# A change to a kernel

A Trainium2 kernel in raw Bass. Each change is traced through the code before it is run; then its result is given, and at the end why.

## The inputs

From the reference program:

~~~python
kernel_name = 'mk_flamingo_gated_d2_seqx_r4_308b7f'
~~~

The reference program's inputs, by name, type and shape:

~~~text
x: float32 [4, 512, 512]
ctx_1024: float32 [4, 512, 256]
fside_BxSx2_0: float32 [4, 512, 2]
g_xattn: float32 [2]
g_ffn: float32 [2]
L0_xattn_in_proj_w: float32 [512, 256]
L0_xattn_conv_w: float32 [512, 1, 4]
L0_xattn_conv_b: float32 [512]
L0_xattn_x_proj_w: float32 [48, 512]
L0_xattn_dt_proj_w: float32 [512, 16]
L0_xattn_dt_proj_b: float32 [512]
L0_xattn_A_log: float32 [512, 16]
L0_xattn_D: float32 [512]
L0_ffn_gate_w: float32 [512, 16]
L0_ffn_expert_bias: float32 [16]
L0_ffn_shared_gate_w: float32 [512, 256]
L0_ffn_shared_up_w: float32 [512, 256]
L0_ffn_shared_down_w: float32 [256, 512]
L0_ffn_experts_gate_up: float32 [16, 512, 512]
L0_ffn_experts_down: float32 [16, 256, 512]
L1_xattn_Wq: float32 [512, 512]
L1_xattn_Wkv: float32 [256, 1024]
L1_xattn_Wout: float32 [512, 512]
L1_xattn_bout: float32 [512]
L1_ffn_w1: float32 [2048, 512]
L1_ffn_w2: float32 [512, 2048]
~~~

## The kernel

This version passes the check below. Parts that the changes do not touch are left out, as marked.

~~~python
from contextlib import ExitStack
import math
import numpy as np
import concourse.bass as bass
from concourse import mybir
F32 = mybir.dt.float32
BF16 = mybir.dt.bfloat16
I32 = mybir.dt.int32
U32 = mybir.dt.uint32
U8 = mybir.dt.uint8
ALU = mybir.AluOpType
ACT = mybir.ActivationFunctionType
AX = mybir.AxisListType
P = 128
B, L, D = 4, 512, 512
# ... lines 16 to 19 left out
KD = D // P
# ... lines 21 to 23 left out
R = 16
# ... lines 25 to 28 left out
def mamba(nc, x_sb, ident, identb, tg, a, c_dram, xg_dram, zeros, s_zero, lead):
# ... lines 30 to 41 left out
    with ExitStack() as ctx:
        def sb(name, shape, dt=F32):
            return ctx.enter_context(nc.sbuf_tensor("m_" + name, shape, dt))
        def sem(name):
            return ctx.enter_context(nc.semaphore("m_" + name))
# ... lines 47 to 78 left out
        py = [ctx.enter_context(nc.psum_tensor(f"m_y{i}", [P, L], F32)) for i in range(E4)]
# ... lines 80 to 143 left out
        def _(sp):
# ... lines 145 to 154 left out
            sp.dma_start(tg[:, 0:2], a["g_xattn"].partition_broadcast(P)).then_inc(s_wld, 16)
            sp.dma_start(tg[:, 2:4], a["g_ffn"].partition_broadcast(P)).then_inc(s_wld, 16)
# ... lines 157 to 162 left out
            def load_c(N):
# ... lines 164 to 166 left out
                for i in range(2):
                    sp.dma_start(C2[64 * i:64 * i + 64, N % RC],
                                 c_dram[p:p + 1, 2 * q + i, :].partition_broadcast(64)).then_inc(s_c[N % RC], 16)
# ... lines 170 to 670 left out
F = 256
KF = F // P
ST = 2 * NT + NE - 1
RING = 4
# ... lines 675 to 678 left out
KB = 3
def moe(nc, x_sb, lead, ident, tg, a, xg_dram, yg_dram, s_zero, early, s_early, attn, s_tab, slot, wk, tab_dram, qk_dram, yo, s_yst, s_pos, s_sct, s_kst):
    with ExitStack() as ctx:
        def sb(name, shape, dt=F32):
            return ctx.enter_context(nc.sbuf_tensor("e_" + name, shape, dt))
        def sem(name):
            return ctx.enter_context(nc.semaphore("e_" + name))
# ... lines 686 to 698 left out
        w1 = sb("w1", [P, RING, KD, 2 * F])
# ... lines 700 to 723 left out
        over = sb("over", [P, ST + 1, NE])
# ... lines 725 to 798 left out
        def _(sp):
# ... lines 800 to 803 left out
            sp.dma_start(bias[:], a["ex_bias"].partition_broadcast(P)).then_inc(s_w, 16)
            sp.dma_start(iota[:], a["iota"].partition_broadcast(P)).then_inc(s_w, 16)
            sp.dma_start(ws2[:], a["sh_down"].rearrange("(k p) e -> p k e", p=P)).then_inc(s_ws[2], 16)
            def load_expert(e, r):
                sp.dma_start(w1[:, r], a["ex_gu"][bass.ds(e, 1)].rearrange("o (k p) f -> p (o k) f", p=P))\
# ... lines 809 to 831 left out
        def _(pool):
# ... lines 833 to 864 left out
            for q in range(HALF):
                pool.dma_start(tab[q * HD:(q + 1) * HD], tab_dram[:, q, :].partition_broadcast(HD)).then_inc(s_tab, 16)
# ... lines 867 to 990 left out
        def _(dve):
# ... lines 992 to 1053 left out
            step = [0]
            def done(ins):
                step[0] += 1
                ins.then_inc(s_r, 1)
                dve.wait_ge(s_r, step[0])
# ... lines 1059 to 1156 left out
        def _(pe):
# ... lines 1158 to 1261 left out
            def routed_up(j, par, e):
                pe.wait_ge(s_wr, e + 1)
                pe.wait_ge(s_xtc, NT + j + 1)
                up(j, lambda k: xgT[:, par, k],
                   lambda k: w1[:, bass.ds(e % RING, 1), k].rearrange("p o f -> p (o f)"), par)
# ... lines 1267 to 1271 left out
            def step(i, m, before, e, last=False):
# ... lines 1273 to 1277 left out
            def pair(i, last=False):
                before, e1 = expert(i * 2), expert(i * 2 + 1)
                step(i, 1, before, e1)
                e2 = expert(i * 2 + 2)
                step(i, 2, e1, e2, last)
# ... lines 1283 to 1326 left out
ITEMS = 2 * B
def attention(nc, x_sb, ident, identb, a, early, s_early, s_tab, slot, wk_route, yg_dram, qk_dram, v_dram, m_dram,
              attn, w1, s_last, ring, bo, g_out, s_bo, s_wo, s_yst, s_ks):
# ... lines 1330 to 1332 left out
    RP, RV = 4, 3
    LATE = 2 * (B - KB)
    with ExitStack() as ctx:
        def sb(name, shape, dt=F32):
            return ctx.enter_context(nc.sbuf_tensor("a_" + name, shape, dt))
        def sem(name):
            return ctx.enter_context(nc.semaphore("a_" + name))
# ... lines 1340 to 1367 left out
        weights = w1[:].rearrange("p k e -> p (k e)")
# ... lines 1369 to 1408 left out
        s_ps = [sem(f"parts_stored{i}") for i in range(RP)]
# ... lines 1410 to 1431 left out
            at = [n for n in range(16) if KEYS[n] == KEYS[j]]
            return at[at.index(j) - 1]
        turn_at = STEP.index("m0")
        after_turn = [n for n in range(16) if KEYS[n] == 0 and
                      [x for x, s in enumerate(STEP) if s[0] == "k"][n] > turn_at][0]
        def no(i, r):
            return i * RG + r
        def after(i, r, k):
            return not isinstance(i, int) or no(i, r) >= k
        def run(eng, step, once=None):
            for r in range(RG):
                step(0, r)
            if once:
                once()
            with eng.Fori(1, NG // RG - 1) as i:
                for r in range(RG):
                    step(i, r)
            for r in range(RG):
                step(NG // RG - 1, r)
        def inside(i, r):
            return not isinstance(i, int) or 0 <= no(i, r) < NG
        @block.sync
        def _(sp):
            def store(n):
                sp.wait_ge(s_p3, n + 1)
                for c in range(2):
                    dst = qk_dram[0, n, :, c * HALF:(c + 1) * HALF].rearrange("a d h t -> (d h) a t")
                    sp.dma_start(dst, parts[n % RP][:, c]).then_inc(s_ps[n % RP], 16)
            def load_qk(i, r):
                g = no(i, r)
                if after(i, r, RG):
                    sp.wait_ge(s_t, 16 * (g - RG + 1))
                for m, (dst, runs) in enumerate(((qs, Q_RUNS), (ks, K_RUNS))):
                    for at, part, count in runs:
                        src = qk_dram[m, bass.ds(i + r // RG, 1), part:part + count]\
                            .rearrange("o a d h t -> (o a d) h t")
                        sp.dma_start(dst[at * HD:(at + count) * HD, r % RG], src[:, r % RG * G4:(r % RG + 1) * G4])\
                            .then_inc(s_ld[r % RG], 16)
            def load_v(i, r):
                g = no(i, r)
                if after(i, r, RG):
                    sp.wait_ge(s_pv, g - RG + 1)
                sp.dma_start(va[:, r % RG], v_dram[bass.ds(g, 1)].rearrange("o p k c -> p (o k) c"))\
                    .then_inc(s_lv[r % RG], 16)
            def maxima(i, r):
                g = no(i, r)
                sp.wait_ge(s_mc, g + 1)
                sp.dma_start(m_dram[bass.ds(g, 1)].rearrange("o r c -> (o r) c"), mT[:, r % 2]).then_inc(s_md, 16)
                sp.wait_ge(s_md, 16 * g + 16)
                sp.dma_start(qs[KR:KM, r % RG].rearrange("a h t -> a (h t)"),
                             m_dram[bass.ds(g, 1)].rearrange("o (a r) c -> (o a) (r c)", a=3))\
                    .then_inc(s_mq[r % RG], 16)
            def step(i, r):
                if not after(i, r, 1):
                    return
                if inside(i, r + 3):
                    load_qk(i, r + 3)
                if inside(i, r + 1):
                    load_v(i, r + 1)
                    maxima(i, r + 1)
            for b in range(B):
                sp.wait_ge(s_vc, TB * (b + 1))
                sp.dma_start(v_dram[b * 8:(b + 1) * 8].rearrange("g p k c -> p g (k c)"),
                             vout[:, b % RV].rearrange("p g k c -> p g (k c)")).then_inc(s_vs[b % RV], 16)
            store(0)
            sp.wait_ge(s_cmb, 3 * NT)
            sp.dma_start(ones_row, a["ones"]).then_inc(s_one, 16)
            sp.wait_ge(s_ps[0], 32)
            for r in range(RG):
                load_qk(0, r)
            for n in range(1, 5):
                store(n)
            maxima(0, 0)
            sp.wait_ge(s_xt, NT)
            sp.wait_ge(s_vs[0], 32)
            for r in range(1, RV):
                sp.wait_ge(s_vs[r], 16)
            load_v(0, 0)
            load_v(0, 1)
            store(5)
# ... lines 1512 to 1524 stand in the diff
        @block.gpsimd
        def _(pool):
            pool.wait_ge(s_yst[0], 16 * (ST - ST // 2))
            pool.wait_ge(s_yst[1], 16 * (ST // 2))
            def inverse_root(b):
                cols = slice(b * TB, (b + 1) * TB)
                pool.wait_ge(s_st, 2 * b + 2)
                pool.tensor_tensor(rstd[:, cols], rstd[:, cols], power[:], ALU.pow).then_inc(s_rs, 1)
            pool.memset(power[:], -0.5).then_inc(s_pw, 1)
            pool.wait_ge(s_pw, 1)
            for t in range(NT):
                if t >= GR:
                    pool.wait_ge(s_cmb, 3 * (t - GR + 1))
                for k in range(2):
                    pool.indirect_dma_start(ring[:, t % GR, k, :], None, yg_dram.rearrange("j p d -> (j p) d"),
                                            bass.IndirectOffsetOnAxis(ap=slot[:, k, t:t + 1], axis=0))\
                        .then_inc(s_gat[t % GR], 16)
                if t in (6, 10, 14):
                    inverse_root(t // TB - 1)
            def rest_1(n):
                pool.wait_ge(s_p1, n + 1)
                if n >= 2:
                    pool.wait_ge(s_p3, n - 1)
                pool.tensor_tensor(r1[n % 2], tc[n % 2], parts[n % RP][:, :, 0], ALU.subtract).then_inc(s_r1, 1)
            def part_3(n):
                pool.wait_ge(s_p2, n + 1)
                pool.tensor_tensor(parts[n % RP][:, :, 2], r1[n % 2], parts[n % RP][:, :, 1], ALU.subtract)\
                    .then_inc(s_p3, 1)
            def sums(n):
                r = n % 2
                pool.wait_ge(s_mu, 2 * n + 2)
                pool.tensor_tensor(tc[r][:, 0], tc[r][:, 0], zs[:, r, 1], ALU.subtract).then_inc(s_qr, 1)
                pool.tensor_tensor(tc[r][:, 1], tc[r][:, 1], zs[:, r, 0], ALU.add).then_inc(s_qr, 1)
            def key_rows(i):
                m, r = 2 * KB + i, i % 2
                b, x, z, out = m // 2, tc[r], zs[:, r], parts[i % RP]
                turn = [tab[:, s, b * L:(b + 1) * L].unsqueeze(1).broadcast_to([P, 2, L]) for s in range(2)]
                pool.wait_ge(s_kc, 2 * i + 2)
                pool.tensor_tensor(x, z, turn[0], ALU.mult).then_inc(s_kx, 1)
                pool.wait_ge(s_kx, 2 * i + 1)
                pool.tensor_tensor(z, z, turn[1], ALU.mult).then_inc(s_kx, 1)
                pool.wait_ge(s_kx, 2 * i + 2)
                pool.tensor_tensor(x[:, 0], x[:, 0], z[:, 1], ALU.subtract).then_inc(s_kr, 1)
                pool.tensor_tensor(x[:, 1], x[:, 1], z[:, 0], ALU.add).then_inc(s_kr, 1)
                pool.wait_ge(s_kr, 2 * i + 2)
                pool.wait_ge(s_ps[i % RP], 32 * ITEMS // RP)
                pool.tensor_copy(out[:, :, 0], x).then_inc(s_kp, 1)
                pool.wait_ge(s_kp, 4 * i + 1)
                pool.tensor_tensor(x, x, out[:, :, 0], ALU.subtract).then_inc(s_kp, 1)
                pool.wait_ge(s_kp, 4 * i + 2)
                pool.tensor_copy(out[:, :, 1], x).then_inc(s_kp, 1)
                pool.wait_ge(s_kp, 4 * i + 3)
                pool.tensor_tensor(out[:, :, 2], x, out[:, :, 1], ALU.subtract).then_inc(s_kp, 1)
                pool.wait_ge(s_kp, 4 * i + 4)
                for c in range(2):
                    dst = qk_dram[1, m, :, c * HALF:(c + 1) * HALF].rearrange("a d h t -> (d h) a t")
                    pool.dma_start(dst, out[:, c]).then_inc(s_ks, 16)
            sums(0)
            rest_1(0)
            sums(1)
            part_3(0)
            inverse_root(3)
            rest_1(1)
            part_3(1)
            sums(2)
            rest_1(2)
            for n in range(3, ITEMS - 1):
                sums(n)
                rest_1(n)
                part_3(n - 1)
            sums(ITEMS - 1)
            part_3(ITEMS - 2)
            rest_1(ITEMS - 1)
# ... lines 1598 to 1603 stand in the diff
            pool.wait_ge(s_xn, NT)
            for t in range(NT):
                pool.tensor_tensor(x_sb[:, t], x_sb[:, t], bo[:], ALU.add).then_inc(s_xb, 1)
        @block.scalar
        def _(act):
            def copy_v(t):
                b = t // TB
                act.wait_ge(s_vm, t + 1)
                if b >= RV:
                    act.wait_ge(s_vs[b % RV], 16 * (b // RV))
                dst = vout[:, b % RV, :, t % TB].rearrange("p g (h c) -> p g h c", h=G4)[:, :, :, 0:HD]
                act.activation(dst, pvm[:, t % 2].rearrange("p (g h d) -> p g h d", h=G4, d=HD), ACT.Copy).then_inc(s_vc, 1)
            def copy_turned(t):
                act.wait_ge(s_xt, t + 1)
                act.activation(xnT[:, :, t * P:(t + 1) * P], psc[0][:, t % 2].rearrange("p (k c) -> p k c", k=KD), ACT.Copy)\
                    .then_inc(s_xtc, 1)
            def normalise_x(t):
                if t % TB == 0:
                    act.wait_ge(s_inv, t // TB + 1)
                if t >= 2:
                    act.wait_ge(s_xt, t - 1)
                act.activation(xn[:, t % 2], x_sb[:, t], ACT.Identity, scale=rstd[:, t:t + 1], bias=nmr[:, t:t + 1])\
                    .then_inc(s_xn, 1)
            def normalise(b):
                for t in range(b * TB, (b + 1) * TB):
                    normalise_x(t)
                    if t > b * TB:
                        copy_turned(t - 1)
                copy_turned((b + 1) * TB - 1)
            def part_1(n):
                act.wait_ge(s_qr, 2 * n + 2)
                if n >= RP:
                    act.wait_ge(s_ps[n % RP], 32 * (n // RP))
                act.activation(parts[n % RP][:, :, 0], tc[n % 2], ACT.Copy).then_inc(s_p1, 1)
            def part_2(n):
                act.wait_ge(s_r1, n + 1)
                act.activation(parts[n % RP][:, :, 1], r1[n % 2], ACT.Copy).then_inc(s_p2, 1)
            def last_parts(done):
                if done == 4:
                    part_2(ITEMS - 1)
            def copy_key(i):
                r, c = i // 2 % 2, i % 2
                act.wait_ge(s_km, i + 1)
                act.wait_ge(s_qr, 2 * (ITEMS - 2 + r) + 2)
                act.activation(zs[:, r, c], pst[:, c], ACT.Copy).then_inc(s_kc, 1)
            def copy_max(i, r, bank=pmt):
                g = no(i, r)
                act.wait_ge(s_mt, g + 1)
                if after(i, r, 2):
                    act.wait_ge(s_md, 16 * (g - 1))
                act.activation(mT[:, r % 2], bank[0:3 * G4 * TB], ACT.Copy).then_inc(s_mc, 1)
            def exps(i, r, j):
                g = no(i, r)
                act.wait_ge(s_t, g * 16 + (j + 1))
                if j == 0 and after(i, r, 2):
                    act.wait_ge(s_pv, g - 1)
                act.activation(pr[r % 2][:, j // TB, j % TB], key_bank[KEYS[j]], ACT.Exp).then_inc(s_e, 1)
            def copy_values(i, r):
                g = no(i, r)
                act.wait_ge(s_pv, g + 1)
                if after(i, r, 2):
                    act.wait_ge(s_d, g - 1)
                act.activation(aT[:, r % 2], ppv, ACT.Copy).then_inc(s_pc, 1)
            def step(i, r):
                j = 0
                for what in STEP:
                    if what[0] == "k":
                        exps(i, r, j)
                        j += 1
                        if not after(i, r, 1):
                            last_parts(j)
                    if what[0] == "m" and after(i, r, 1) and inside(i, r + 1):
                        copy_max(i, r + 1)
                    if what == "c" and after(i, r, 1):
                        copy_values(i, r - 1)
            act.wait_ge(s_vone, 1)
            for t in range(12):
                copy_v(t)
            normalise_x(0)
            for t in range(12, NT):
# ... lines 1684 to 1697 left out
            for n in range(3, ITEMS - 1):
# ... lines 1699 to 1702 left out
            part_2(ITEMS - 2)
            copy_key(1)
            part_1(ITEMS - 1)
# ... lines 1706 to 1708 left out
            run(act, step)
            copy_values(NG // RG, -1)
        @block.vector
        def _(dve):
# ... lines 1713 to 1779 left out
            def step(i, r):
# ... lines 1781 to 1815 left out
            dve.wait_ge(s_mu, 2 * ITEMS)
            dve.memset(ppv, 0.0).then_inc(s_zero, 1)
            run(dve, step, lambda: dve.wait_ge(s_kr, 2 * LATE))
# ... lines 1819 to 1821 left out
        def _(pe):
# ... lines 1823 to 1868 left out
            def by_key(i, r, j):
# ... lines 1870 to 1872 left out
                if j == KEYS.index(2) and not after(i, r, 1):
                    pe.wait_ge(s_mu, 2 * ITEMS)
# ... lines 1875 to 1903 left out
            def step(i, r):
# ... lines 1905 to 1921 left out
            def key_block(i):
                f = (2 * KB + i // 2) % 2 * 2 + i % 2
                if i < 2:
                    pe.wait_ge(s_mu, 2 * ITEMS - 2)
# ... lines 1926 to 1974 left out
            pe.wait_ge(s_kc, 2 * LATE)
            run(pe, step)
# ... lines 1977 to 1979 left out
FF = 2048
KH = FF // P
QMAX, QMIN = 127.0, -128.0
def attention_out_and_ffn(nc, x_sb, ident, identb, tg, a, attn, early, w1, s_w, ring, s_wo, out):
    with ExitStack() as ctx:
        def sb(name, shape, dt=F32):
            return ctx.enter_context(nc.sbuf_tensor("f_" + name, shape, dt))
        def sem(name):
            return ctx.enter_context(nc.semaphore("f_" + name))
# ... lines 1989 to 2006 left out
        xn = w1[:].rearrange("p k (t d) -> p (k t) d", d=D)
# ... lines 2008 to 2063 left out
        def run(eng, step, lag):
            for i in range(STEPS):
                for r in range(2):
                    step(i, r)
            with eng.Fori(STEPS, NT // 2) as i:
                for r in range(2):
                    step(i, r)
            for i in range(NT // 2, NT // 2 + (lag + 1) // 2):
                for r in range(2):
                    step(i, r)
# ... lines 2074 to 2121 left out
        def _(act):
            weights = ((w1[:], w1q, s_w), (w2, w2q[:], s_w2))
# ... lines 2124 to 2158 left out
            def step(i, r):
# ... lines 2160 to 2175 left out
            run(act, step, 1)
# ... lines 2177 to 2180 left out
        def _(dve):
# ... lines 2182 to 2271 left out
            def step(i, r):
# ... lines 2273 to 2316 left out
            run(dve, step, LAG)
        @block.tensor
        def _(pe):
# ... lines 2320 to 2348 left out
            def step(i, r):
# ... lines 2350 to 2374 left out
            run(pe, step, LAG)
def build(nc, a, out):
# ... lines 2377 to 2381 left out
    qk_dram = dram("qk_dram", (2, 2 * B, 3, HD, HD, L), BF16)
# ... lines 2383 to 2385 left out
    with ExitStack() as ctx:
# ... lines 2387 to 2411 left out
        w1 = ctx.enter_context(nc.sbuf_tensor("w1_sb", [P, KD, FF], F32))
        ring = ctx.enter_context(nc.sbuf_tensor("ring_sb", [P, GR, 2, D], F32))
        bo = ctx.enter_context(nc.sbuf_tensor("bo_sb", [P, D], F32))
        s_last = ctx.enter_context(nc.semaphore("last_weights_loaded"))
        s_bo = ctx.enter_context(nc.semaphore("out_bias_loaded"))
        s_wo = ctx.enter_context(nc.semaphore("out_weights_loaded"))
        s_ks = ctx.enter_context(nc.semaphore("last_keys_stored"))
        attention(nc, x_sb, ident, identb, a, early, s_early, s_tab, slot, wk, yg_dram, qk_dram, v_dram, m_dram,
                  attn, w1, s_last, ring, bo, tg[:, 1:2], s_bo, s_wo, s_yst, s_ks)
        attention_out_and_ffn(nc, x_sb, ident, identb, tg[:, 1:4:2], a, attn, early, w1, s_last, ring, s_wo, out)
# ... lines 2422 to 2424 left out
def laid_out(z):
# ... lines 2426 to 2431 left out
    return {
# ... lines 2433 to 2456 left out
        "bo": z["L1_xattn_bout"],
        "w1T": z["L1_ffn_w1"].T,
# ... lines 2459 to 2482 left out
~~~

## The check

Each version is built for the chip and then run in the instruction-level simulator with its race detector on. The run must end, and the outputs must be finite and agree with the reference within bounds. A version can fail by a data race, a semaphore race, a deadlock, NaN or inf, wrong values, a read of memory that it has not written, or a refusal by the build. The simulator fills memory that was never written with NaN and refuses most reads of bytes that still belong to an earlier tile. The race detector takes semaphore waits and drains, with what follows from them, as order. Queue order serves between TensorE's matmuls and transposes, except in the row-tile case below; on another engine it does not order a compute instruction's write after an earlier compute instruction's read, whatever the distance. It also counts as data races, when nothing orders them, two engines on one PSUM bank and 32-partition quadrant, reads included; two matmuls from different row tiles of one tiling mode into one bank and quadrant; and two Pool instructions in which different Q7 cores both read or both write the same 16 partitions, the cores being counted from each operand's start partition. A wait on an engine's compute instruction covers its earlier compute instructions. Most reads of SBUF or PSUM bytes last written under another tensor's name are refused, padding included.

## Change 1, to the kernel above

~~~diff
--- before.py
+++ after.py
@@ -1512,13 +1512,7 @@
             maxima(0, 1)
             for n in range(ITEMS - 2, ITEMS):
                 store(n)
-            def last_weights():
-                for r in range(RP):
-                    sp.wait_ge(s_ps[r], 32 * ITEMS // RP)
-                sp.wait_ge(s_ks, 32 * LATE)
-                sp.dma_start(w1[:], a["w1T"].rearrange("(k p) e -> p k e", p=P)).then_inc(s_last, 16)
-                sp.dma_start(bo[:], a["bo"].partition_broadcast(P)).then_inc(s_bo, 16)
-            run(sp, step, last_weights)
+            run(sp, step, lambda: sp.wait_ge(s_ks, 32 * LATE))
             sp.wait_ge(s_t, 16 * (NG - 2))
             sp.dma_start(flat[:, half // 2:half // 2 + KD * D].rearrange("p (k e) -> p k e", k=KD),
                          a["wo"].rearrange("(k p) e -> p k e", p=P)).then_inc(s_wo, 16)
@@ -1598,6 +1592,11 @@
             part_3(ITEMS - 1)
             for i in range(LATE):
                 key_rows(i)
+            pool.dma_start(bo[:], a["bo"].partition_broadcast(P)).then_inc(s_bo, 16)
+            for r in range(RP):
+                pool.wait_ge(s_ps[r], 32 * ITEMS // RP)
+            pool.wait_ge(s_ks, 32 * LATE)
+            pool.dma_start(w1[:], a["w1T"].rearrange("(k p) e -> p k e", p=P)).then_inc(s_last, 16)
             pool.wait_ge(s_bo, 16)
             pool.tensor_scalar(bo[:], bo[:], g_out, None, ALU.mult).then_inc(s_bg, 1)
             pool.wait_ge(s_bg, 1)
~~~

### Trace

1. The diff, hunk by hunk.
   - Hunk 1, SP stream. `last_weights` goes away. With it go four waits `s_ps[r] >= 32 * ITEMS // RP`, the `w1` load on `s_last` and the `bo` load on `s_bo`. The wait `s_ks >= 32 * LATE` stays, as the `once` of `run`.
   - Hunk 2, Pool stream, after `key_rows`. The `bo` load is issued, then four `s_ps` waits, the `s_ks` wait, and the `w1` load. The old `s_bo` wait and the multiply on `bo` follow.

2. Constants. B = 4 gives ITEMS = 8 and KB = 3 gives LATE = 2. RP = 4, so `32 * ITEMS // RP` is 64 and `32 * LATE` is 64. `store(n)` issues two DMAs of 16 each on `s_ps[n % 4]`. Ring place r therefore takes 32 from item r and 32 from item r + 4. `s_ks` takes 2 × 16 per late item, 64 in all. Every threshold is reachable.

3. Are the moved DMAs legal on Pool? `bo` is F32 SBUF [P, D], filled from DRAM through `partition_broadcast`, as `tab` already is from Pool. `w1` is F32 [128, 4, 2048] = 32 KiB per partition, with 8 KiB contiguous runs. The reference data is F32, and no accumulate, cast or transpose is asked for. The Trainium skill's page on DMA lets GpSimd issue plain copies. Nothing is refused here.

4. Could Pool hang? `s_ps` reaches 64 once SP issues `store(6)` and `store(7)`, which wait for `s_p3` 7 and 8. Pool's `part_3(6)` and `part_3(7)` precede `key_rows`, so they are already issued. `s_ks` 64 comes from Pool's own DMAs, issued before the wait. `s_bo` 16 comes from the DMA issued just above. SP blocks on `s_ks` only after its steps for i = 0; the old code blocked there too. No cycle shows in the printed waits.

5. Does the new `w1` load overwrite live bytes? `weights` is a view of `w1`, but its carving is left out. The new place keeps `s_ps` 64 on all four places and `s_ks` 64. Pool has also waited on `s_kc` 4, `s_p1`, `s_p2` and `s_mu` 16, so the projection matmuls and the rotation operands are behind it. The old place also followed `maxima` for the first groups. Whether any buffer in `w1` depended on that extra order cannot be settled from the printed lines, so this stays a minor doubt.

6. Does the `bo` load race? `bo` is a tensor of its own. Its printed uses in attention are on Pool: the multiply waits for `s_bo` 16, and the additions come after `s_bg`. The load now comes earlier, before the `s_ps` waits, and touches none of the parts. This closes for the printed users.

7. The removed `s_ps` waits also stood on SP, so what else on SP depended on them? SP writes DRAM with `sp.dma_start(dst, parts[n % RP][:, c])` into `qk_dram[0, n]`. SP reads it back in `load_qk`, with `src = qk_dram[m, bass.ds(i + r // RG, 1), part:part + count]`. For m = 0 these are the query parts of item i + r // RG. `load_qk` itself waits only for `s_t`, which frees the SBUF slot and says nothing of DRAM.

8. Does one queue suffice? The Trainium skill's page on DMA says that a DMA reading what an earlier DMA wrote must wait on the earlier one's completion semaphore, and that the same engine or queue does not order them. A semaphore path is therefore needed for each item.

9. First trips, items 0 to 3.
   - Item 0: SP waits for `s_ps[0] >= 32` before `load_qk(0, r)`.
   - Item 1, read from the tail of i = 0: ACT's `part_1(5)` waits for `s_ps[1] >= 32`. Its `s_p1` leads through `rest_1(5)`, `part_2(5)` and `part_3(5)` to `s_p3` 6, which SP's `store(5)` waits for. Ordered.
   - Items 2 and 3: the same way, through `part_1(6)` and `part_1(7)` and SP's waits for `s_p3` 7 and 8. Ordered.

10. Middle trips, items 4 and 5. Their stores bring `s_ps[0]` and `s_ps[1]` to 64. `key_rows(0)` waits for `s_ps[0] >= 64` and `key_rows(1)` for `s_ps[1] >= 64`, both before the copies whose DMAs raise `s_ks`. SP waits for `s_ks` 64 before its loop. Ordered through Pool.

11. Last trips, items 6 and 7. Their stores bring `s_ps[2]` and `s_ps[3]` from 32 to 64. `key_rows` runs only for i = 0 and 1, so it never waits on those two. ACT's waits at n = 6 and 7 ask for 32 only, which is met by items 2 and 3. The 64 was awaited by SP in `last_weights`, and now only by Pool after the `s_ks` DMAs were issued. Could `s_ks` 64 still imply it? No: those DMAs precede the new waits in Pool's order.

12. Does a later chain from Pool come back to SP? After the new waits Pool raises `s_last`, `s_bg` and `s_xb`. SP's `step` waits for `s_t`, `s_pv`, `s_mc` and `s_md`. The printed ACT steps wait for `s_mt`, `s_t`, `s_pv`, `s_md`, `s_d` and, in the first step, `s_r1`, and PE's printed wait before `run` is `s_kc`. DVE's `once` waits for `s_kr` 4, raised before the new Pool waits. The inner PE and DVE steps are partly left out, but none of the printed waits carries the missing order.

13. Is this only a matter of time? The stores of items 6 and 7 are issued long before their reads, so the bytes would very likely have landed and the values be right. The race detector judges by semaphore order, though, and elapsed groups do not count. The write of `qk_dram[0, 6]` and its read by `load_qk` are unordered on every schedule; item 7 likewise.

14. Weighing. Legality, counts and progress hold, and the late keys are covered by the `s_ks` wait kept on SP. The certain fault is the DRAM read-after-write on the query parts of items 6 and 7, whose waits moved to another engine. The doubt about `w1` ranks below it and would be of the same class. The forecast is a data race on `qk_dram`.

Verdict before the run: it fails with a data race (chance of passing: 6 in 100).

### Result

The version passed the check. It also gave the right result on a Trainium2 chip.

## Why change 1 passed

A near version failed with a data race:

~~~text
RaceCondition: Single-core race (core 0)
READ(qk_dram) without proper synchronization with prior op WRITE(qk_dram) that updates last_keys_stored to 16, but this READ only waited on last_keys_stored >= 0. Both are SDMA packets (numbered per (queue, engine) ring, over the whole run, in the order their producers registered them): prior is packets on SWDGE queue 0 (qPoolDynamic) engines 0,1,2,3,4,5,6,7,8,9,10,11,12,13,14,15 (#97 on engine 0); current is packets on HWDGE queue of SP (qSPDynamicHW) engines 0,1,2,3,4,5,6,7,8,9,10,11,12,13,14,15 (#465 on engine 0): different DMA queues, and nothing but a waited semaphore orders packets acros [cut]
[cut]
~~~

From that version to this one:

~~~diff
--- before.py
+++ after.py
@@ -1513,5 +1513,5 @@
             for n in range(ITEMS - 2, ITEMS):
                 store(n)
-            run(sp, step)
+            run(sp, step, lambda: sp.wait_ge(s_ks, 32 * LATE))
             sp.wait_ge(s_t, 16 * (NG - 2))
             sp.dma_start(flat[:, half // 2:half // 2 + KD * D].rearrange("p (k e) -> p k e", k=KD),
~~~

The riskiest read is `load_qk` for items 6 and 7 of `qk_dram`.

**Keys (m = 1).** Pool stores these rows in `key_rows`: m = 6 and 7, two DMAs each, so `s_ks` ends at 64. SP reads them on another queue. `run(sp, step, lambda: sp.wait_ge(s_ks, 32 * LATE))` waits for 64 after the i = 0 steps and before any later item. The near version has plain `run(sp, step)`. Its message shows this pair: a Pool write raising `last_keys_stored` to 16, and an SP read that waited for >= 0.

**Queries (m = 0).** SP stores items 6 and 7 before `run`, with no direct `s_ps` wait for 64 left on SP. Inside `run`, `maxima` issues a later SP DMA, then does `sp.wait_ge(s_md, 16 * g + 16)`. The Trainium skill's page on DMA says each engine's increment is strongly ordered and lands after that engine's earlier writes. The stores cover 128 partitions. The maxima DMA covers 48 rows, taking G4 = 4 as inferred from the shapes, so both spread over 16 engines. `maxima(0, 2)` already covers the stores, long before item 6 is read. Likely this satisfied the detector. Queue order alone would disagree with the skill page.

The `w1` load keeps its old `s_ps` and `s_ks` waits, now on Pool.

The trace in hindsight. Step 12 went wrong. It names `s_md` among SP's waits and then says that none of the waits carries the order. It did not ask which DMA raises `s_md`, or when that DMA is issued. The printed `maxima` gives both: `.then_inc(s_md, 16)` on SP, then `sp.wait_ge(s_md, 16 * g + 16)`. In `run` these come after `store(6)` and `store(7)`.

Step 8 asked for a semaphore path for each item, and that holds; the steps after it looked for such a path only through each store's own semaphore. The same skill page says that a strongly ordered increment follows every earlier write of its SDMA engine. A fully awaited later SP DMA on all 16 engines therefore covers these SP stores.

Step 13's "unordered on every schedule" is false for the same reason. Step 11 is right that the `s_ps` 64 waits moved to Pool and that `s_ks` does not imply them, but they were not the only cover. Step 14 rightly took the keys as covered by the decisive `s_ks` wait, but its "certain fault" on the queries was not there.

To carry over. When DMA completion waits move to another engine, list the waits that stay on the reader for later DMAs, and check whether those DMAs are on the same DMA queue as the earlier store and use every SDMA engine of it. Keep a completion wait, on the reader or in a chain that reaches it, for data stored from another engine's queue.
